# A change to a kernel

A Trainium2 kernel in Tile for eight cores. Each change is traced through the code before it is run; then its result is given, and at the end why.

## The inputs

From the reference program:

~~~python
kernel_name = 'mk_seq_preln_d1_jaxref_r4_ef8656'
~~~

The reference program's inputs, by name, type and shape, before any split over the cores:

~~~text
L0_attn_hidden_states: bfloat16 [1, 2048, 512]
L0_attn_in_proj_w: bfloat16 [512, 2576]
L0_attn_conv_w: bfloat16 [1536, 4]
L0_attn_conv_b: bfloat16 [1536]
L0_attn_dt_bias: bfloat16 [16]
L0_attn_A_log: bfloat16 [16]
L0_attn_D: bfloat16 [16]
L0_attn_norm_w: bfloat16 [1024]
L0_attn_out_proj_w: bfloat16 [1024, 512]
L0_attn_ln1_w: bfloat16 [512]
L0_attn_ln2_w: bfloat16 [512]
L0_attn_gate_w: bfloat16 [512, 2048]
L0_attn_up_w: bfloat16 [512, 2048]
L0_attn_down_w: bfloat16 [2048, 512]
L0_ffn_Wr: bfloat16 [512, 8]
L0_ffn_Wg: bfloat16 [8, 512, 352]
L0_ffn_Wu: bfloat16 [8, 512, 352]
L0_ffn_Wd: bfloat16 [8, 352, 512]
~~~

## The kernel

This version passes the check below. Parts that the changes do not touch are left out, as marked.

~~~python
import numpy as np
import ml_dtypes
import concourse.bass as bass
import concourse.tile as tile
from concourse import mybir
BF = mybir.dt.bfloat16
F32 = mybir.dt.float32
U32 = mybir.dt.uint32
AF = mybir.ActivationFunctionType
OP = mybir.AluOpType
AX = mybir.AxisListType
P = 128
NCORE = 8
GROUPS = [list(range(8))]
T = 256
D = 512
H = 16
EPS = 1e-5
NF = 22
A = "L0_attn_"
def input_shard_spec():
    return {}
def bc(ap, axis, n):
    ap = ap.unsqueeze(axis)
    shape = list(ap.shape)
    shape[axis] = n
    return ap.to_broadcast(shape)
def kernel(tc, ins, outs):
# ... lines 29 to 44 left out
    NC_ = const_np.shape[1]
# ... lines 46 to 58 left out
    with (
        tc.tile_pool(name="wts", bufs=1) as wp,
        tc.tile_pool(name="const", bufs=1) as cp,
        tc.tile_pool(name="act", bufs=1) as ap_,
        tc.tile_pool(name="wk", bufs=2) as wk,
        tc.tile_pool(name="ps", bufs=8, space=bass.MemoryType.PSUM) as pp,
    ):
        def bank(dt=F32):
            n = 512 if dt == F32 else 1024
            return pp.tile([P, n], dt, name="bank", tag="bank")
        pid = nc.sync.partition_id()
        x = ins[A + "hidden_states"][0]
        xt = cp.tile([P, 2, D], BF, name="xt")
        xh = cp.tile([3, D], BF, name="xh")
        rows = cp.tile([1, 72], BF, name="rows")
        const = cp.tile([P, NC_], BF, name="const")
        vrow = cp.tile([28, P], BF, name="vrow")
        wrow = cp.tile([12, 512], BF, name="wrow")
        selc = cp.tile([48, 1024], BF, name="selc")
        ident = const[:, 0:128]
        tri = const[:, 128:384].bitcast(F32)
        mneg = const[:, 384:512]
        swap = const[:, 512:640]
        sel48 = const[0:48, 640:656]
# ... lines 83 to 88 left out
        nc.scalar.dma_start(out=rows[:, 0:16], in_=ins[A + "dt_bias"][:].unsqueeze(0))
        nc.scalar.dma_start(out=rows[:, 16:32], in_=ins[A + "A_log"][:].unsqueeze(0))
        nc.scalar.dma_start(out=rows[:, 32:48], in_=ins[A + "D"][:].unsqueeze(0))
        nc.gpsimd.dma_start(out=wrow[:], in_=ins[A + "conv_w"].rearrange("(t p) k -> t (p k)", p=P))
        nc.gpsimd.dma_start(out=vrow[16:28, :], in_=ins[A + "conv_b"].rearrange("(t p) -> t p", p=P))
        nc.gpsimd.dma_start(out=vrow[4:8, :], in_=ins[A + "ln2_w"].rearrange("(k p) -> k p", p=P))
        nc.gpsimd.dma_start(out=vrow[8:16, :], in_=ins[A + "norm_w"].rearrange("(k p) -> k p", p=P))
        win_d = ins[A + "in_proj_w"].rearrange("(k p) n -> p k n", p=P)
        w_in = wp.tile([P, 4, 1552], BF, name="w_in", tag="WA")
        w_z = wp.tile([P, 4, 1024], BF, name="w_z", tag="WC")
# ... lines 99 to 102 left out
        wo = wp.tile([P, 8, D], BF, name="wo")
        nc.sync.dma_start(out=wo[:], in_=ins[A + "out_proj_w"].rearrange("(k p) n -> p k n", p=P))
        wgate = wp.tile([P, 4, 2048], BF, name="wgate")
        wup = wp.tile([P, 4, 2048], BF, name="wup")
        gd = ins[A + "gate_w"].rearrange("(k p) n -> p k n", p=P)
        ud = ins[A + "up_w"].rearrange("(k p) n -> p k n", p=P)
        for q in range(2):
# ... lines 110 to 112 left out
        wdown = wp.tile([P, 16, D], BF, name="wdown")
        nc.sync.dma_start(out=wdown[:], in_=ins[A + "down_w"].rearrange("(k p) n -> p k n", p=P))
        wr = cp.tile([P, 4, 8], BF, name="wr")
        nc.sync.dma_start(out=wr[:], in_=ins["L0_ffn_Wr"].rearrange("(k p) e -> p k e", p=P))
        st = cp.tile([P, 3, 6], F32, name="st")
        mv = cp.tile([P, 3, 2], F32, name="mv")
        mhalf = cp.tile([P, 3], F32, name="mhalf")
        sc1 = cp.tile([P, 3, 3], F32, name="sc1")
        ones_r = cp.tile([1, P], BF, name="ones_r")
        ones_f = cp.tile([P, P], F32, name="ones_f")
        ones_b = cp.tile([P, 1], BF, name="ones_b")
        warm = cp.tile([P, 4], F32, name="warm")
# ... lines 125 to 131 left out
        nc.vector.memset(mv[:], 1.0)
        for c in range(2):
            nc.vector.bn_stats(out=st[:, c], in_=xt[:, c])
        nc.vector.bn_stats(out=st[0:3, 2], in_=xh[:])
        for c in range(2):
            nc.vector.bn_aggr(out=mv[:, c], in_=st[:, c])
        nc.vector.bn_aggr(out=mv[0:3, 2], in_=st[0:3, 2])
        nc.vector.tensor_scalar(out=sc1[:, :, 0], in0=mv[:, :, 1], scalar1=1.0 + EPS,
                                scalar2=EPS * EPS, op0=OP.mult, op1=OP.add)
        nc.gpsimd.tensor_tensor(out=sc1[:, :, 0], in0=sc1[:, :, 0], in1=mhalf[:], op=OP.pow)
        ptv_ = bank(BF)
# ... lines 143 to 146 left out
        prow = bank()
        nc.tensor.matmul(prow[:, 0:72], lhsT=ones_r[:], rhs=rows[:], start=True, stop=True)
        vT = cp.tile([P, 76], F32, name="vT")
        bcr = cp.tile([P, 72], F32, name="bcr")
        nc.vector.tensor_copy(out=vT[:], in_=ptv_[:, 0:76])
        nc.vector.tensor_copy(out=bcr[:], in_=prow[:, 0:72])
        ln1, ln2, nw, cbf = vT[:, 0:4], vT[:, 4:8], vT[:, 8:16], vT[:, 16:28]
        cw = vT[:, 28:76].rearrange("p (k t) -> p k t", k=4)
        dtb, alog, dsk = bcr[:, 0:16], bcr[:, 16:32], bcr[:, 32:48]
        coret, iota = bcr[:, 48:64], bcr[:, 64:72]
        diag = ap_.tile([P, 12, 4, P], BF, name="diag", tag="bigA")
        ea = cp.tile([P, H], F32, name="ea")
# ... lines 159 to 162 left out
        nc.vector.tensor_tensor(out=sc1[0:3, 2, 0:1], in0=sc1[0:3, 2, 0:1], in1=coret[0:3, 8:9], op=OP.mult)
        ht = cp.tile([P, 2, D], BF, name="ht")
        hh = cp.tile([3, D], BF, name="hh")
        xn = cp.tile([P, 2, D], F32, name="xn")
# ... lines 167 to 169 left out
        nc.vector.tensor_scalar(out=hh[:], in0=xh[:], scalar1=mv[0:3, 2, 0:1],
                                scalar2=sc1[0:3, 2, 0:1], op0=OP.subtract, op1=OP.mult)
        hT = cp.tile([P, 4, 259], BF, name="hT")
        for c in range(2):
            pt = bank(BF)
            ptv = pt[:, 0:512].rearrange("p (k t) -> p k t", k=4)
# ... lines 176 to 179 left out
        pth = bank(BF)
        pthv = pth[:, 0:16].rearrange("p (k t) -> p k t", k=4)
# ... lines 182 to 184 left out
        for t in (2, 3):
            for k in range(4):
                nc.vector.tensor_scalar(out=diag[:, t, k], in0=ident, scalar1=cw[:, k, t:t + 1], scalar2=None,
                                        op0=OP.mult)
        for t in range(4, 12):
# ... lines 190 to 195 left out
        dt = cp.tile([P, 2, H], F32, name="dt")
        s_ = [cp.tile([P, 2, H], F32, name=f"sp{i}") for i in range(6)]
# ... lines 198 to 211 left out
        dA = cp.tile([P, 2, H], F32, name="dA")
        nc.vector.scalar_tensor_tensor(out=dA[:], in0=dt[:], scalar=-1.0, in1=bc(ea[:], 1, 2),
                                       op0=OP.mult, op1=OP.mult)
        pre = ap_.tile([P, 12, 259], BF, name="pre", tag="Q0")
        cact = ap_.tile([P, 12, T], BF, name="cact", tag="Q1")
        def in_proj(t):
            ps = bank()
            for k in range(4):
                nc.tensor.matmul(ps[:, 0:259], lhsT=w_in[:, k, t * P:(t + 1) * P], rhs=hT[:, k, :],
                                 start=(k == 0), stop=(k == 3))
            if t < 4 or t % 2 == 0:
                nc.scalar.copy(out=pre[:, t], in_=ps[:, 0:259])
            else:
                nc.vector.tensor_copy(out=pre[:, t], in_=ps[:, 0:259])
        def conv(t):
            pcv = bank()
            for k in range(4):
                nc.tensor.matmul(pcv[:, 0:T], lhsT=diag[:, t, k, :], rhs=pre[:, t, k:k + T],
                                 start=(k == 0), stop=(k == 3))
            nc.scalar.activation(out=cact[:, t], in_=pcv[:, 0:T], func=AF.Silu, bias=cbf[:, t:t + 1])
        in_proj(0)
        in_proj(1)
        for t in range(2, 4):
            in_proj(t)
            conv(t - 2)
        in_proj(4)
        conv(2)
        conv(3)
        in_proj(5)
# ... lines 241 to 244 left out
        dac = cp.tile([P, 2, H], F32, name="dac")
        tot = cp.tile([P, 2, H], F32, name="tot")
        nc.vector.tensor_copy(out=dac[:].rearrange("p c h -> p (c h)"), in_=pc[:, 0:32])
        nc.vector.tensor_copy(out=tot[:].rearrange("p c h -> p (c h)"), in_=pc[:, 32:64])
        dif = cp.tile([P, 2, H], F32, name="dif")
        nc.vector.tensor_tensor(out=dif[:], in0=tot[:], in1=dac[:], op=OP.subtract)
        ds = cp.tile([P, 2, H], F32, name="ds")
        nc.scalar.activation(out=ds[:], in_=dif[:], func=AF.Exp)
        dtd = cp.tile([P, 2, H], F32, name="dtd")
        nc.vector.tensor_tensor(out=dtd[:], in0=ds[:], in1=dt[:], op=OP.mult)
        totc = cp.tile([P, 2, 8], F32, name="totc")
        for hf in range(2):
# ... lines 257 to 259 left out
        cdec = cp.tile([P, 2, 8], F32, name="cdec")
        nc.scalar.activation(out=cdec[:], in_=totc[:], func=AF.Exp)
        xb_tok = ap_.tile([P, 2, 512], BF, name="xb_tok")
# ... lines 263 to 268 left out
        def heads(tile_, c):
            return tile_[:, c].rearrange("p (g j n) -> p g j n", g=4, j=4)
        def per_head(s, c):
            return bc(s[:, c].rearrange("p (g j) -> p g j", g=4), 3, 64)
        xdtd = ap_.tile([P, 2, 1024], BF, name="xdtd", tag="Q2")
        xdt = ap_.tile([P, 2, 1024], BF, name="xdt", tag="Q3")
        xD = ap_.tile([P, 2, 1024], BF, name="xD", tag="Q4")
        xvs = [bc(xb_tok[:, c, 0:256].rearrange("p (g n) -> p g n", g=4), 2, 4) for c in range(2)]
# ... lines 277 to 293 left out
        stA = ap_.tile([P, 8, 64], F32, name="stA", tag="ST")
        send = ap_.tile([P, 528], BF, name="send")
        nc.vector.tensor_copy(out=stA[:].rearrange("p k n -> p (k n)"), in_=pst[0][:])
        stmp = ap_.tile([P, 8, 64], F32, name="stmp", tag="SB")
# ... lines 298 to 301 left out
        recv = ap_.tile([P, 8, 528], BF, name="recv", tag="RA")
        zs = ap_.tile([P, 8, T], BF, name="zs", tag="Q5")
        mt = ap_.tile([P, 2, H, P], BF, name="mt", tag="MT")
        ed = ap_.tile([P, 8, T], BF, name="ed", tag="Q2")
        cs = ap_.tile([P, 8, T], BF, name="cs", tag="Q6")
        with tc.collective(replica_groups=GROUPS, shared_outs=[recv[:]], sems=1) as cc:
            inc = cc.remote_dma_broadcast_einops(recv[:], send[:], remote_sem=cc.sems[0],
                                                 repeat="R p f -> S p R f")
            for c in range(2):
                nc.gpsimd.tensor_tensor(out=heads(xD, c), in0=xvs[c],
                                        in1=bc(dsk.rearrange("p (g j) -> p g j", g=4), 3, 64), op=OP.mult)
            for k in range(8):
                nc.gpsimd.tensor_tensor(out=wo[:, k], in0=wo[:, k], in1=nw[:, k:k + 1].to_broadcast([P, D]),
                                        op=OP.mult)
            cc.wait_inc(cc.sems[0], inc, acquire=[recv[:]])
        d3 = cp.tile([P, 2, 3, H], BF, name="d3")
        r1 = cp.tile([P, 2, H], F32, name="r1")
        r2 = cp.tile([P, 2, H], F32, name="r2")
# ... lines 320 to 324 left out
        for c in range(2):
            nc.vector.tensor_tensor(out=heads(xdt, c), in0=xvs[c], in1=per_head(dt, c), op=OP.mult)
# ... lines 327 to 331 left out
        bsw = cp.tile([P, 2, T], BF, name="bsw")
# ... lines 333 to 335 left out
        pd = bank(BF)
# ... lines 337 to 339 left out
        dT = cp.tile([48, 2, P], BF, name="dT")
        dTn = cp.tile([48, 2, P], BF, name="dTn")
        nc.vector.tensor_copy(out=dT[:].rearrange("p c t -> p (c t)"), in_=pd[0:48, 0:256])
        nc.vector.tensor_scalar(out=dTn[:].rearrange("p c t -> p (c t)"), in0=pd[0:48, 0:256],
                                scalar1=-1.0, scalar2=None, op0=OP.mult)
# ... lines 345 to 358 left out
        def decay(c, un):
            gp, hf = un // 2, un % 2
            h0 = 8 * gp + hf
            ps = bank()
            psv = ps[:].rearrange("p (j q) -> p j q", j=4)
            for j in range(4):
                nc.tensor.matmul(psv[:, j], lhsT=bc(sel48[:, h0 + 2 * j], 1, P), rhs=dT[:, c],
                                 start=(j == 0), stop=False, skip_group_check=True)
            nc.tensor.matmul(psv, lhsT=dTn[:, c], rhs=bc(sel48[:, h0:h0 + 7:2], 2, P),
                             start=False, stop=False, skip_group_check=True)
            nc.tensor.matmul(psv, lhsT=ident, rhs=bc(mneg, 1, 4), start=False, stop=True,
                             skip_group_check=True)
            lx = wk.tile([P, 512], BF, name="lx", tag="bk", bufs=7)
            nc.scalar.activation(out=lx[:], in_=ps[:], func=AF.Exp)
            pg = bank()
            hs = slice(hf * 64, (hf + 1) * 64)
            for gl in range(2):
                g = 2 * gp + gl
                bt = cact[hs, 2 + gp] if gl == hf else bsw[hs, gp]
                nc.tensor.matmul(pg[:, gl * 256:(gl + 1) * 256].rearrange("p (a q) -> p a q", a=2),
                                 lhsT=bt[:, c * P:(c + 1) * P],
                                 rhs=cact[hs, 4 + 2 * g:6 + 2 * g, c * P:(c + 1) * P], start=True, stop=True,
                                 skip_group_check=True)
            nc.vector.tensor_tensor(out=mt[:, c, 4 * un:4 * un + 4].rearrange("p j q -> p (j q)"),
                                    in0=pg[:], in1=lx[:], op=OP.mult)
        def cscale(b):
            ps = bank()
            for i in range(2):
                t = 2 * b + i
                nc.tensor.matmul(ps[:, i * T:(i + 1) * T], lhsT=selc[:, t * P:(t + 1) * P],
                                 rhs=dT[:].rearrange("p c t -> p (c t)"), start=True, stop=True)
            nc.scalar.activation(out=ed[:, 2 * b:2 * b + 2].rearrange("p a t -> p (a t)"), in_=ps[:], func=AF.Exp)
            nc.vector.tensor_tensor(out=cs[:, 2 * b:2 * b + 2], in0=cact[:, 4 + 2 * b:6 + 2 * b],
                                    in1=ed[:, 2 * b:2 * b + 2], op=OP.mult)
        for g in range(4):
            decay(0, g)
            cscale(g)
        for g in range(4):
            decay(1, g)
        lm = cp.tile([P, 8, 8], F32, name="lm")
        nc.vector.tensor_tensor(out=lm[:], in0=recv[:, :, 512:528].bitcast(F32), in1=bc(coret[:, 0:8], 2, 8),
                                op=OP.mult)
        suf = cp.tile([P, 8, 8], F32, name="suf")
        nc.vector.memset(suf[:, 7], 0.0)
        for j in range(6, -1, -1):
            nc.vector.tensor_tensor(out=suf[:, j], in0=suf[:, j + 1], in1=lm[:, j + 1], op=OP.add)
        wgt = cp.tile([P, 8, 8], F32, name="wgt")
        nc.scalar.activation(out=wgt[:].rearrange("p a b -> p (a b)"), in_=suf[:].rearrange("p a b -> p (a b)"),
                             func=AF.Exp)
        nc.vector.tensor_tensor(out=wgt[:], in0=wgt[:], in1=bc(coret[:, 0:8], 2, 8), op=OP.mult)
        for j in range(8):
            eng = nc.gpsimd if j in (1, 4, 6) else nc.vector
            eng.tensor_tensor(out=recv[:, j, 0:512].rearrange("p (k n) -> p k n", k=8),
                              in0=recv[:, j, 0:512].rearrange("p (k n) -> p k n", k=8),
                              in1=bc(wgt[:, j], 2, 64), op=OP.mult)
        yz = ap_.tile([P, 8, T], BF, name="yz", tag="Q7")
        sq = ap_.tile([P, 8, T], BF, name="sq", tag="SQ")
        nc.vector.tensor_scalar(out=sc1[:, 0:2, 1], in0=mv[:, 0:2, 1], scalar1=EPS, scalar2=None, op0=OP.add)
        nc.gpsimd.tensor_tensor(out=sc1[:, 0:2, 1], in0=sc1[:, 0:2, 1], in1=mhalf[:, 0:2], op=OP.pow)
        for c in range(2):
            nc.gpsimd.tensor_scalar(out=xn[:, c], in0=xt[:, c], scalar1=mv[:, c, 0:1],
                                    scalar2=sc1[:, c, 1:2], op0=OP.subtract, op1=OP.mult)
        ybk = [[None, None], [None, None]]
        def y_diag(c):
            for b in range(2):
                py = bank()
                for i in range(4):
                    k = 4 * b + i
                    nc.tensor.matmul(py[:, i * P:(i + 1) * P], lhsT=xD[:, c, k * P:(k + 1) * P],
                                     rhs=ident, start=(i == 0), stop=False, skip_group_check=True)
                for i in range(4):
                    for f in range(2):
                        h = 8 * b + 2 * i + f
                        nc.tensor.matmul(py[f * 64:(f + 1) * 64, i * P:(i + 1) * P],
                                         lhsT=xdt[:, c, h * 64:(h + 1) * 64], rhs=mt[:, c, 8 * b + 4 * f + i],
                                         start=False, stop=False, skip_group_check=True)
                ybk[c][b] = py
        def y_off(c):
            cc_ = slice(c * P, (c + 1) * P)
            for b in range(2):
                py = ybk[c][b]
                for i in range(4):
                    for f in range(2):
                        t = 4 * b + i
                        fs = slice(f * 64, (f + 1) * 64)
                        nc.tensor.matmul(py[fs, i * P:(i + 1) * P], lhsT=prev[fs, c, t, :],
                                         rhs=cs[fs, t, cc_], start=False, stop=True, skip_group_check=True)
                nc.vector.tensor_tensor(out=yz[:, 4 * b:4 * b + 4, cc_],
                                        in0=py[:].rearrange("p (a t) -> p a t", a=4),
                                        in1=zs[:, 4 * b:4 * b + 4, cc_], op=OP.mult)
                nc.gpsimd.tensor_tensor(out=sq[:, 4 * b:4 * b + 4, cc_], in0=yz[:, 4 * b:4 * b + 4, cc_],
                                        in1=yz[:, 4 * b:4 * b + 4, cc_], op=OP.mult)
        y_diag(0)
        pp_ = bank()
        for j in range(8):
            nc.tensor.matmul(pp_[:], lhsT=ident, rhs=recv[:, j, 0:512], start=(j == 0), stop=(j == 7))
        prev = ap_.tile([P, 2, 8, 64], BF, name="prev")
        nc.scalar.copy(out=prev[:, 0].rearrange("p k n -> p (k n)"), in_=pp_[:])
        ptmp = ap_.tile([P, 8, 64], F32, name="ptmp", tag="SB")
        nc.vector.tensor_tensor(out=ptmp[:], in0=pp_[:].rearrange("p (k n) -> p k n", k=8),
                                in1=bc(cdec[:, 0], 2, 64), op=OP.mult)
        nc.vector.tensor_tensor(out=prev[:, 1], in0=ptmp[:], in1=stA[:], op=OP.add)
        y_diag(1)
        h1 = xn
        h2T = cp.tile([P, 2, 4, P], BF, name="h2T")
        xh1 = xn
        for c in range(2):
            y_off(c)
# ... lines 467 to 474 left out
            rs = wk.tile([P, 4], F32, name="rs")
# ... lines 476 to 480 left out
            junk = wk.tile([P, D], BF, name="junk", tag="bk", bufs=7)
# ... lines 482 to 485 left out
            h2 = wk.tile([P, D], BF, name="h2", tag="bk", bufs=7)
            nc.vector.tensor_scalar(out=h2[:], in0=h1[:, c], scalar1=rs[:, 2:3], scalar2=None, op0=OP.mult)
            pt = bank(BF)
# ... lines 489 to 492 left out
            nc.gpsimd.tensor_tensor(out=xh1[:, c], in0=h1[:, c], in1=xt[:, c], op=OP.add)
        fa = ap_.tile([P, 2, 16, P], BF, name="fa", tag="MT")
        def wsl(w, k, f):
            return w[k][:, f * P:(f + 1) * P] if isinstance(w, list) else w[:, k, f * P:(f + 1) * P]
        def gate_up(c, b, wgt_, wut_, rhs, nt, dst, scale=None):
            pg = bank()
            pu = bank()
            for i in range(nt):
                f = b * 4 + i
                for k in range(4):
                    nc.tensor.matmul(pg[:, i * P:(i + 1) * P], lhsT=wsl(wgt_, k, f),
                                     rhs=rhs[:, k], start=(k == 0), stop=(k == 3))
            sg = wk.tile([P, 512], BF, name="sg", tag="bk", bufs=7)
            nc.scalar.activation(out=sg[:, 0:nt * P], in_=pg[:, 0:nt * P], func=AF.Silu)
            for i in range(nt):
                f = b * 4 + i
                for k in range(4):
                    nc.tensor.matmul(pu[:, i * P:(i + 1) * P], lhsT=wsl(wut_, k, f),
                                     rhs=rhs[:, k], start=(k == 0), stop=(k == 3))
            if scale is None:
                nc.vector.tensor_tensor(out=dst, in0=pu[:, 0:nt * P], in1=sg[:, 0:nt * P], op=OP.mult)
            else:
                pcb = bank()
                for i in range(nt):
                    f = b * 4 + i
                    nc.tensor.matmul(pcb[:, i * P:(i + 1) * P], lhsT=sele[:, f * P:(f + 1) * P], rhs=scale,
                                     start=True, stop=True)
                su = wk.tile([P, 512], BF, name="su", tag="bk", bufs=7)
                nc.vector.tensor_tensor(out=su[:, 0:nt * P], in0=pu[:, 0:nt * P], in1=sg[:, 0:nt * P], op=OP.mult)
                nc.vector.tensor_tensor(out=dst, in0=pcb[:, 0:nt * P], in1=su[:, 0:nt * P], op=OP.mult)
        sele = ap_.tile([8, NF * P], BF, name="sele", tag="SQ")
        nc.sync.dma_start(out=sele[:], in_=sele_d[:, :])
        wg, wu = [], []
        for q in range(4):
            for i, (nm, lst) in enumerate((("Wg", wg), ("Wu", wu))):
                w = ap_.tile([P, 8, 352], BF, name=f"{nm}{q}", tag=f"Q{(0, 2, 3, 4, 1, 6, 5, 7)[2 * q + i]}")
# ... lines 529 to 531 left out
        wdd = ins["L0_ffn_Wd"][:, :, :].rearrange("e i n -> (e i) n").rearrange("(k p) n -> p k n", p=P)
        wds = []
        for i, (tg, n) in enumerate((("WA", 8), ("WB", 8), ("WC", 6))):
            w = wp.tile([P, n, D], BF, name=f"wd{i}", tag=tg)
            nc.sync.dma_start(out=w[:], in_=wdd[:, 8 * i:8 * i + n])
            wds.append(w)
        x2 = xn
        xnT = cp.tile([P, 2, 4, P], BF, name="xnT")
        cT = cp.tile([8, 2, P], BF, name="cT")
        for c in range(2):
            for b in range(4):
                gate_up(c, b, wgate, wup, h2T[:, c], 4, fa[:, c, 4 * b:4 * b + 4].rearrange("p f t -> p (f t)"))
# ... lines 544 to 547 left out
            s6 = wk.tile([P, 6], F32, name="s6")
            m2 = wk.tile([P, 4], F32, name="m2")
# ... lines 550 to 553 left out
            xn2 = wk.tile([P, D], BF, name="xn2", tag="bk", bufs=7)
            nc.vector.tensor_scalar(out=xn2[:], in0=x2[:, c], scalar1=m2[:, 0:1], scalar2=m2[:, 2:3],
                                    op0=OP.subtract, op1=OP.mult)
            pt = bank(BF)
# ... lines 558 to 561 left out
            pr_ = bank()
            for k in range(4):
                nc.tensor.matmul(pr_[:, 0:8], lhsT=xnT[:, c, k], rhs=wr[:, k], start=(k == 0), stop=(k == 3))
            lg = wk.tile([P, 8], F32, name="lg")
            top = wk.tile([P, 8], F32, name="top")
            idx = wk.tile([P, 8], U32, name="idx")
            idf = wk.tile([P, 2], F32, name="idf")
            pb = wk.tile([P, 4], F32, name="pb")
            oh = wk.tile([P, 2, 8], F32, name="oh")
            cmb = wk.tile([P, 8], BF, name="cmb")
# ... lines 572 to 585 left out
            ptc = bank(BF)
            nc.tensor.transpose(out=ptc[0:8, 0:P], in_=cmb[:], identity=ident)
            nc.vector.tensor_copy(out=cT[:, c], in_=ptc[0:8, 0:P])
        hm = ap_.tile([P, 2, NF, P], BF, name="hm", tag="bigA")
        for c in range(2):
            for b in range(6):
                nt = 4 if b < 5 else 2
                gate_up(c, b, wg, wu, xnT[:, c], nt,
                        hm[:, c, 4 * b:4 * b + nt].rearrange("p f t -> p (f t)"), scale=cT[:, c])
        every_ = [ap_.tile([P, 8, D], BF, name=f"every{c}", tag=("RA", "MT")[c]) for c in range(2)]
        fin = ap_.tile([P, 2, D], BF, name="fin", tag="ST")
        for c in range(2):
            pf = bank()
            for k in range(NF):
                nc.tensor.matmul(pf[:], lhsT=hm[:, c, k], rhs=wds[k // 8][:, k % 8], start=(k == 0), stop=(k == NF - 1))
            nc.vector.tensor_tensor(out=fin[:, c], in0=pf[:], in1=x2[:, c], op=OP.add)
            with tc.collective(replica_groups=GROUPS, shared_outs=[every_[c][:]], sems=1) as cc:
# ... lines 603 to 608 left out
~~~

## The check

Each version is built for the chip and then run in the instruction-level simulator with its race detector on. The run must end, and the outputs must be finite and agree with the reference within bounds. A version can fail by a data race, a semaphore race, a deadlock, NaN or inf, wrong values, a read of memory that it has not written, or a refusal by the build. The simulator fills memory that was never written with NaN and refuses most reads of bytes that still belong to an earlier tile. Tile gives a tile its slot at its first write; tiles of one tag take their slots in the order in which the code first writes them, while other ready work may be reordered; a deadlock over slots is found when the kernel is built. The race detector takes semaphore waits and drains, with what follows from them, as order. Queue order serves between TensorE's matmuls and transposes, except in the row-tile case below; on another engine it does not order a compute instruction's write after an earlier compute instruction's read, whatever the distance. It also counts as data races, when nothing orders them, two engines on one PSUM bank and 32-partition quadrant, reads included; two matmuls from different row tiles of one tiling mode into one bank and quadrant; and two Pool instructions in which different Q7 cores both read or both write the same 16 partitions, the cores being counted from each operand's start partition. A wait on an engine's compute instruction covers its earlier compute instructions. Most reads of SBUF or PSUM bytes last written under another tensor's name are refused, padding included.

## Change 1, to the kernel above

~~~diff
--- before.py
+++ after.py
@@ -1,3 +1,4 @@
+from contextlib import ExitStack
 import numpy as np
 import ml_dtypes
 import concourse.bass as bass
@@ -62,10 +63,13 @@
         tc.tile_pool(name="act", bufs=1) as ap_,
         tc.tile_pool(name="wk", bufs=2) as wk,
         tc.tile_pool(name="ps", bufs=8, space=bass.MemoryType.PSUM) as pp,
+        ExitStack() as ordered,
     ):
         def bank(dt=F32):
             n = 512 if dt == F32 else 1024
             return pp.tile([P, n], dt, name="bank", tag="bank")
+        ET = mybir.EngineType
+        ordered.enter_context(tc.manual_schedule(engines={ET.PE, ET.DVE, ET.Activation, ET.Pool, ET.SP}))
         pid = nc.sync.partition_id()
         x = ins[A + "hidden_states"][0]
         xt = cp.tile([P, 2, D], BF, name="xt")
@@ -86,13 +90,13 @@
         nc.sync.dma_start(out=rows[:, 48:72], in_=core_d[bass.ds(pid, 1), :])
         nc.scalar.dma_start(out=const[:], in_=const_d[:, :])
         nc.scalar.dma_start(out=vrow[0:4, :], in_=ins[A + "ln1_w"].rearrange("(k p) -> k p", p=P))
+        nc.gpsimd.dma_start(out=wrow[:], in_=ins[A + "conv_w"].rearrange("(t p) k -> t (p k)", p=P))
+        nc.gpsimd.dma_start(out=vrow[4:8, :], in_=ins[A + "ln2_w"].rearrange("(k p) -> k p", p=P))
+        nc.gpsimd.dma_start(out=vrow[8:16, :], in_=ins[A + "norm_w"].rearrange("(k p) -> k p", p=P))
+        nc.scalar.dma_start(out=vrow[16:28, :], in_=ins[A + "conv_b"].rearrange("(t p) -> t p", p=P))
         nc.scalar.dma_start(out=rows[:, 0:16], in_=ins[A + "dt_bias"][:].unsqueeze(0))
         nc.scalar.dma_start(out=rows[:, 16:32], in_=ins[A + "A_log"][:].unsqueeze(0))
         nc.scalar.dma_start(out=rows[:, 32:48], in_=ins[A + "D"][:].unsqueeze(0))
-        nc.gpsimd.dma_start(out=wrow[:], in_=ins[A + "conv_w"].rearrange("(t p) k -> t (p k)", p=P))
-        nc.gpsimd.dma_start(out=vrow[16:28, :], in_=ins[A + "conv_b"].rearrange("(t p) -> t p", p=P))
-        nc.gpsimd.dma_start(out=vrow[4:8, :], in_=ins[A + "ln2_w"].rearrange("(k p) -> k p", p=P))
-        nc.gpsimd.dma_start(out=vrow[8:16, :], in_=ins[A + "norm_w"].rearrange("(k p) -> k p", p=P))
         win_d = ins[A + "in_proj_w"].rearrange("(k p) n -> p k n", p=P)
         w_in = wp.tile([P, 4, 1552], BF, name="w_in", tag="WA")
         w_z = wp.tile([P, 4, 1024], BF, name="w_z", tag="WC")
@@ -106,14 +110,13 @@
         wup = wp.tile([P, 4, 2048], BF, name="wup")
         gd = ins[A + "gate_w"].rearrange("(k p) n -> p k n", p=P)
         ud = ins[A + "up_w"].rearrange("(k p) n -> p k n", p=P)
-        for q in range(2):
+        def load_ffn(q):
             s = slice(q * 1024, (q + 1) * 1024)
             nc.sync.dma_start(out=wgate[:, :, s], in_=gd[:, :, s])
             nc.sync.dma_start(out=wup[:, :, s], in_=ud[:, :, s])
+        load_ffn(0)
         wdown = wp.tile([P, 16, D], BF, name="wdown")
-        nc.sync.dma_start(out=wdown[:], in_=ins[A + "down_w"].rearrange("(k p) n -> p k n", p=P))
         wr = cp.tile([P, 4, 8], BF, name="wr")
-        nc.sync.dma_start(out=wr[:], in_=ins["L0_ffn_Wr"].rearrange("(k p) e -> p k e", p=P))
         st = cp.tile([P, 3, 6], F32, name="st")
         mv = cp.tile([P, 3, 2], F32, name="mv")
         mhalf = cp.tile([P, 3], F32, name="mhalf")
@@ -129,16 +132,22 @@
         nc.gpsimd.memset(ones_f[:], 1.0)
         nc.gpsimd.memset(ones_b[:], 1.0)
         nc.vector.memset(ones_r[:], 1.0)
-        nc.vector.memset(mv[:], 1.0)
+        lm = cp.tile([P, 16, 8], F32, name="lm")
+        nc.vector.memset(lm[:], 0.0)
+        def stats(sl, src):
+            nc.vector.bn_stats(out=st[sl], in_=src)
         for c in range(2):
             nc.vector.bn_stats(out=st[:, c], in_=xt[:, c])
+        for c in range(2):
+            nc.vector.bn_aggr(out=mv[:, c], in_=st[:, c])
+        nc.vector.tensor_scalar(out=sc1[:, 0:2, 0], in0=mv[:, 0:2, 1], scalar1=1.0 + EPS,
+                                scalar2=EPS * EPS, op0=OP.mult, op1=OP.add)
+        nc.gpsimd.tensor_tensor(out=sc1[:, 0:2, 0], in0=sc1[:, 0:2, 0], in1=mhalf[:, 0:2], op=OP.pow)
         nc.vector.bn_stats(out=st[0:3, 2], in_=xh[:])
-        for c in range(2):
-            nc.vector.bn_aggr(out=mv[:, c], in_=st[:, c])
         nc.vector.bn_aggr(out=mv[0:3, 2], in_=st[0:3, 2])
-        nc.vector.tensor_scalar(out=sc1[:, :, 0], in0=mv[:, :, 1], scalar1=1.0 + EPS,
+        nc.vector.tensor_scalar(out=sc1[0:3, 2, 0:1], in0=mv[0:3, 2, 1:2], scalar1=1.0 + EPS,
                                 scalar2=EPS * EPS, op0=OP.mult, op1=OP.add)
-        nc.gpsimd.tensor_tensor(out=sc1[:, :, 0], in0=sc1[:, :, 0], in1=mhalf[:], op=OP.pow)
+        nc.gpsimd.tensor_tensor(out=sc1[0:3, 2, 0:1], in0=sc1[0:3, 2, 0:1], in1=mhalf[0:3, 0:1], op=OP.pow)
         ptv_ = bank(BF)
         nc.tensor.transpose(out=ptv_[:, 0:28], in_=vrow[:], identity=ident[0:28, 0:28])
         for k in range(4):
@@ -148,8 +157,8 @@
         nc.tensor.matmul(prow[:, 0:72], lhsT=ones_r[:], rhs=rows[:], start=True, stop=True)
         vT = cp.tile([P, 76], F32, name="vT")
         bcr = cp.tile([P, 72], F32, name="bcr")
-        nc.vector.tensor_copy(out=vT[:], in_=ptv_[:, 0:76])
-        nc.vector.tensor_copy(out=bcr[:], in_=prow[:, 0:72])
+        nc.scalar.copy(out=vT[:], in_=ptv_[:, 0:76])
+        nc.scalar.copy(out=bcr[:], in_=prow[:, 0:72])
         ln1, ln2, nw, cbf = vT[:, 0:4], vT[:, 4:8], vT[:, 8:16], vT[:, 16:28]
         cw = vT[:, 28:76].rearrange("p (k t) -> p k t", k=4)
         dtb, alog, dsk = bcr[:, 0:16], bcr[:, 16:32], bcr[:, 32:48]
@@ -160,33 +169,31 @@
         for t in (0, 1):
             for k in range(4):
                 nc.scalar.activation(out=diag[:, t, k], in_=ident, func=AF.Copy, scale=cw[:, k, t:t + 1])
-        nc.vector.tensor_tensor(out=sc1[0:3, 2, 0:1], in0=sc1[0:3, 2, 0:1], in1=coret[0:3, 8:9], op=OP.mult)
         ht = cp.tile([P, 2, D], BF, name="ht")
         hh = cp.tile([3, D], BF, name="hh")
         xn = cp.tile([P, 2, D], F32, name="xn")
         for c in range(2):
             nc.vector.tensor_scalar(out=ht[:, c], in0=xt[:, c], scalar1=mv[:, c, 0:1],
                                     scalar2=sc1[:, c, 0:1], op0=OP.subtract, op1=OP.mult)
+        nc.vector.tensor_tensor(out=sc1[0:3, 2, 0:1], in0=sc1[0:3, 2, 0:1], in1=coret[0:3, 8:9], op=OP.mult)
         nc.vector.tensor_scalar(out=hh[:], in0=xh[:], scalar1=mv[0:3, 2, 0:1],
                                 scalar2=sc1[0:3, 2, 0:1], op0=OP.subtract, op1=OP.mult)
         hT = cp.tile([P, 4, 259], BF, name="hT")
-        for c in range(2):
-            pt = bank(BF)
-            ptv = pt[:, 0:512].rearrange("p (k t) -> p k t", k=4)
+        pts = [bank(BF) for c in range(3)]
+        for c in range(2):
+            ptv = pts[c][:, 0:512].rearrange("p (k t) -> p k t", k=4)
             for k in range(4):
                 nc.tensor.transpose(out=ptv[:, k, :], in_=ht[:, c, k * P:(k + 1) * P], identity=ident)
             nc.vector.tensor_tensor(out=hT[:, :, 3 + c * P:3 + (c + 1) * P], in0=ptv,
                                     in1=bc(ln1, 2, P), op=OP.mult)
-        pth = bank(BF)
-        pthv = pth[:, 0:16].rearrange("p (k t) -> p k t", k=4)
+        pthv = pts[2][:, 0:16].rearrange("p (k t) -> p k t", k=4)
         for k in range(4):
             nc.tensor.transpose(out=pthv[:, k, 0:3], in_=hh[:, k * P:(k + 1) * P], identity=ident[0:3, 0:3])
         nc.vector.tensor_tensor(out=hT[:, :, 0:3], in0=pthv[:, :, 0:3], in1=bc(ln1, 2, 3), op=OP.mult)
-        for t in (2, 3):
-            for k in range(4):
-                nc.vector.tensor_scalar(out=diag[:, t, k], in0=ident, scalar1=cw[:, k, t:t + 1], scalar2=None,
-                                        op0=OP.mult)
-        for t in range(4, 12):
+        recv = ap_.tile([P, 8, 528], BF, name="recv", tag="RA")
+        exchange = ExitStack()
+        cc = exchange.enter_context(tc.collective(replica_groups=GROUPS, shared_outs=[recv[:]], sems=1))
+        for t in range(2, 12):
             nc.gpsimd.tensor_tensor(out=diag[:, t], in0=bc(ident, 1, 4), in1=bc(cw[:, :, t], 2, P), op=OP.mult)
         pdt = bank()
         for c in range(2):
@@ -219,7 +226,7 @@
             for k in range(4):
                 nc.tensor.matmul(ps[:, 0:259], lhsT=w_in[:, k, t * P:(t + 1) * P], rhs=hT[:, k, :],
                                  start=(k == 0), stop=(k == 3))
-            if t < 4 or t % 2 == 0:
+            if t < 6 or t % 2 == 0:
                 nc.scalar.copy(out=pre[:, t], in_=ps[:, 0:259])
             else:
                 nc.vector.tensor_copy(out=pre[:, t], in_=ps[:, 0:259])
@@ -231,13 +238,14 @@
             nc.scalar.activation(out=cact[:, t], in_=pcv[:, 0:T], func=AF.Silu, bias=cbf[:, t:t + 1])
         in_proj(0)
         in_proj(1)
-        for t in range(2, 4):
-            in_proj(t)
-            conv(t - 2)
+        in_proj(2)
+        conv(0)
+        in_proj(3)
+        conv(1)
         in_proj(4)
         conv(2)
+        in_proj(5)
         conv(3)
-        in_proj(5)
         pc = bank()
         dA2 = dA[:].rearrange("p c h -> p (c h)")
         nc.tensor.matmul(pc[:, 0:32], lhsT=tri, rhs=dA2, start=True, stop=True)
@@ -299,21 +307,24 @@
         nc.vector.tensor_tensor(out=send[:, 0:512], in0=stmp[:].rearrange("p k n -> p (k n)"),
                                 in1=pst[1][:], op=OP.add)
         nc.vector.tensor_tensor(out=send[:, 512:528].bitcast(F32), in0=totc[:, 0], in1=totc[:, 1], op=OP.add)
-        recv = ap_.tile([P, 8, 528], BF, name="recv", tag="RA")
         zs = ap_.tile([P, 8, T], BF, name="zs", tag="Q5")
         mt = ap_.tile([P, 2, H, P], BF, name="mt", tag="MT")
         ed = ap_.tile([P, 8, T], BF, name="ed", tag="Q2")
         cs = ap_.tile([P, 8, T], BF, name="cs", tag="Q6")
-        with tc.collective(replica_groups=GROUPS, shared_outs=[recv[:]], sems=1) as cc:
-            inc = cc.remote_dma_broadcast_einops(recv[:], send[:], remote_sem=cc.sems[0],
-                                                 repeat="R p f -> S p R f")
-            for c in range(2):
-                nc.gpsimd.tensor_tensor(out=heads(xD, c), in0=xvs[c],
-                                        in1=bc(dsk.rearrange("p (g j) -> p g j", g=4), 3, 64), op=OP.mult)
-            for k in range(8):
-                nc.gpsimd.tensor_tensor(out=wo[:, k], in0=wo[:, k], in1=nw[:, k:k + 1].to_broadcast([P, D]),
-                                        op=OP.mult)
-            cc.wait_inc(cc.sems[0], inc, acquire=[recv[:]])
+        inc = cc.remote_dma_broadcast_einops(recv[:], send[:], remote_sem=cc.sems[0],
+                                             repeat="R p f -> S p R f")
+        nc.gpsimd.memset(wgate[:, 0, 1024:1026], 0.0)
+        load_ffn(1)
+        nc.sync.dma_start(out=wdown[:], in_=ins[A + "down_w"].rearrange("(k p) n -> p k n", p=P))
+        nc.sync.dma_start(out=wr[:], in_=ins["L0_ffn_Wr"].rearrange("(k p) e -> p k e", p=P))
+        for c in range(2):
+            nc.gpsimd.tensor_tensor(out=heads(xD, c), in0=xvs[c],
+                                    in1=bc(dsk.rearrange("p (g j) -> p g j", g=4), 3, 64), op=OP.mult)
+        nc.vector.tensor_scalar(out=sc1[:, 0:2, 1], in0=mv[:, 0:2, 1], scalar1=EPS, scalar2=None, op0=OP.add)
+        nc.gpsimd.tensor_tensor(out=sc1[:, 0:2, 1], in0=sc1[:, 0:2, 1], in1=mhalf[:, 0:2], op=OP.pow)
+        for k in range(4):
+            nc.gpsimd.tensor_tensor(out=wo[:, k], in0=wo[:, k], in1=nw[:, k:k + 1].to_broadcast([P, D]),
+                                    op=OP.mult)
         d3 = cp.tile([P, 2, 3, H], BF, name="d3")
         r1 = cp.tile([P, 2, H], F32, name="r1")
         r2 = cp.tile([P, 2, H], F32, name="r2")
@@ -322,8 +333,6 @@
         nc.vector.tensor_copy(out=d3[:, :, 1], in_=r1[:])
         nc.vector.tensor_tensor(out=r2[:], in0=r1[:], in1=d3[:, :, 1], op=OP.subtract)
         nc.vector.tensor_copy(out=d3[:, :, 2], in_=r2[:])
-        for c in range(2):
-            nc.vector.tensor_tensor(out=heads(xdt, c), in0=xvs[c], in1=per_head(dt, c), op=OP.mult)
         in_proj(8)
         conv(6)
         pbs = bank()
@@ -338,10 +347,9 @@
             nc.tensor.transpose(out=pd[0:48, c * P:(c + 1) * P],
                                 in_=d3[:, c].rearrange("p s h -> p (s h)"), identity=ident)
         dT = cp.tile([48, 2, P], BF, name="dT")
-        dTn = cp.tile([48, 2, P], BF, name="dTn")
         nc.vector.tensor_copy(out=dT[:].rearrange("p c t -> p (c t)"), in_=pd[0:48, 0:256])
-        nc.vector.tensor_scalar(out=dTn[:].rearrange("p c t -> p (c t)"), in0=pd[0:48, 0:256],
-                                scalar1=-1.0, scalar2=None, op0=OP.mult)
+        for c in range(2):
+            nc.vector.tensor_tensor(out=heads(xdt, c), in0=xvs[c], in1=per_head(dt, c), op=OP.mult)
         in_proj(10)
         conv(8)
         in_proj(11)
@@ -356,18 +364,22 @@
             nc.scalar.activation(out=zs[:, 2 * b:2 * b + 2].rearrange("p a t -> p (a t)"), in_=ps[:], func=AF.Silu)
             if b < 2:
                 conv(10 + b)
+        dbank = {}
+        def decay_init(c, un):
+            gp, hf = un // 2, un % 2
+            h0 = 8 * gp + hf
+            ps = bank()
+            nc.vector.tensor_tensor(out=ps[:].rearrange("p (j q) -> p j q", j=4), in0=bc(mneg, 1, 4),
+                                    in1=bc(dac[:, c, h0:h0 + 7:2], 2, P), op=OP.subtract)
+            dbank[c, un] = ps
         def decay(c, un):
             gp, hf = un // 2, un % 2
             h0 = 8 * gp + hf
-            ps = bank()
+            ps = dbank.pop((c, un))
             psv = ps[:].rearrange("p (j q) -> p j q", j=4)
             for j in range(4):
                 nc.tensor.matmul(psv[:, j], lhsT=bc(sel48[:, h0 + 2 * j], 1, P), rhs=dT[:, c],
-                                 start=(j == 0), stop=False, skip_group_check=True)
-            nc.tensor.matmul(psv, lhsT=dTn[:, c], rhs=bc(sel48[:, h0:h0 + 7:2], 2, P),
-                             start=False, stop=False, skip_group_check=True)
-            nc.tensor.matmul(psv, lhsT=ident, rhs=bc(mneg, 1, 4), start=False, stop=True,
-                             skip_group_check=True)
+                                 start=False, stop=(j == 3), skip_group_check=True)
             lx = wk.tile([P, 512], BF, name="lx", tag="bk", bufs=7)
             nc.scalar.activation(out=lx[:], in_=ps[:], func=AF.Exp)
             pg = bank()
@@ -390,34 +402,35 @@
             nc.scalar.activation(out=ed[:, 2 * b:2 * b + 2].rearrange("p a t -> p (a t)"), in_=ps[:], func=AF.Exp)
             nc.vector.tensor_tensor(out=cs[:, 2 * b:2 * b + 2], in0=cact[:, 4 + 2 * b:6 + 2 * b],
                                     in1=ed[:, 2 * b:2 * b + 2], op=OP.mult)
-        for g in range(4):
-            decay(0, g)
-            cscale(g)
-        for g in range(4):
-            decay(1, g)
-        lm = cp.tile([P, 8, 8], F32, name="lm")
-        nc.vector.tensor_tensor(out=lm[:], in0=recv[:, :, 512:528].bitcast(F32), in1=bc(coret[:, 0:8], 2, 8),
-                                op=OP.mult)
-        suf = cp.tile([P, 8, 8], F32, name="suf")
-        nc.vector.memset(suf[:, 7], 0.0)
-        for j in range(6, -1, -1):
-            nc.vector.tensor_tensor(out=suf[:, j], in0=suf[:, j + 1], in1=lm[:, j + 1], op=OP.add)
+        prev = ap_.tile([P, 2, 8, 64], BF, name="prev")
         wgt = cp.tile([P, 8, 8], F32, name="wgt")
-        nc.scalar.activation(out=wgt[:].rearrange("p a b -> p (a b)"), in_=suf[:].rearrange("p a b -> p (a b)"),
-                             func=AF.Exp)
-        nc.vector.tensor_tensor(out=wgt[:], in0=wgt[:], in1=bc(coret[:, 0:8], 2, 8), op=OP.mult)
-        for j in range(8):
-            eng = nc.gpsimd if j in (1, 4, 6) else nc.vector
-            eng.tensor_tensor(out=recv[:, j, 0:512].rearrange("p (k n) -> p k n", k=8),
-                              in0=recv[:, j, 0:512].rearrange("p (k n) -> p k n", k=8),
-                              in1=bc(wgt[:, j], 2, 64), op=OP.mult)
+        suf = cp.tile([P, 3, 16, 8], F32, name="suf")
+        nc.vector.memset(suf[:], 0.0)
+        def weigh():
+            nc.vector.tensor_tensor(out=lm[:, 0:8], in0=recv[:, :, 512:528].bitcast(F32),
+                                    in1=bc(coret[:, 0:8], 2, 8), op=OP.mult)
+            nc.vector.tensor_tensor(out=suf[:, 0, 0:8], in0=lm[:, 1:9], in1=lm[:, 2:10], op=OP.add)
+            nc.vector.tensor_tensor(out=suf[:, 1, 0:8], in0=suf[:, 0, 0:8], in1=suf[:, 0, 2:10], op=OP.add)
+            nc.vector.tensor_tensor(out=suf[:, 2, 0:8], in0=suf[:, 1, 0:8], in1=suf[:, 1, 4:12], op=OP.add)
+            nc.scalar.activation(out=wgt[:], in_=suf[:, 2, 0:8], func=AF.Exp)
+            nc.vector.tensor_tensor(out=wgt[:], in0=wgt[:], in1=bc(coret[:, 0:8], 2, 8), op=OP.mult)
+            for j in range(8):
+                eng = nc.gpsimd if j in (1, 4, 6) else nc.vector
+                eng.tensor_tensor(out=recv[:, j, 0:512].rearrange("p (k n) -> p k n", k=8),
+                                  in0=recv[:, j, 0:512].rearrange("p (k n) -> p k n", k=8),
+                                  in1=bc(wgt[:, j], 2, 64), op=OP.mult)
+        def entering():
+            pp_ = bank()
+            order = (0, 2, 3, 1, 5, 7, 4, 6)
+            for i, j in enumerate(order):
+                nc.tensor.matmul(pp_[:], lhsT=ident, rhs=recv[:, j, 0:512], start=(i == 0), stop=(i == 7))
+            nc.scalar.copy(out=prev[:, 0].rearrange("p k n -> p (k n)"), in_=pp_[:])
+            ptmp = ap_.tile([P, 8, 64], F32, name="ptmp", tag="SB")
+            nc.vector.tensor_tensor(out=ptmp[:], in0=pp_[:].rearrange("p (k n) -> p k n", k=8),
+                                    in1=bc(cdec[:, 0], 2, 64), op=OP.mult)
+            nc.vector.tensor_tensor(out=prev[:, 1], in0=ptmp[:], in1=stA[:], op=OP.add)
         yz = ap_.tile([P, 8, T], BF, name="yz", tag="Q7")
         sq = ap_.tile([P, 8, T], BF, name="sq", tag="SQ")
-        nc.vector.tensor_scalar(out=sc1[:, 0:2, 1], in0=mv[:, 0:2, 1], scalar1=EPS, scalar2=None, op0=OP.add)
-        nc.gpsimd.tensor_tensor(out=sc1[:, 0:2, 1], in0=sc1[:, 0:2, 1], in1=mhalf[:, 0:2], op=OP.pow)
-        for c in range(2):
-            nc.gpsimd.tensor_scalar(out=xn[:, c], in0=xt[:, c], scalar1=mv[:, c, 0:1],
-                                    scalar2=sc1[:, c, 1:2], op0=OP.subtract, op1=OP.mult)
         ybk = [[None, None], [None, None]]
         def y_diag(c):
             for b in range(2):
@@ -446,24 +459,36 @@
                 nc.vector.tensor_tensor(out=yz[:, 4 * b:4 * b + 4, cc_],
                                         in0=py[:].rearrange("p (a t) -> p a t", a=4),
                                         in1=zs[:, 4 * b:4 * b + 4, cc_], op=OP.mult)
-                nc.gpsimd.tensor_tensor(out=sq[:, 4 * b:4 * b + 4, cc_], in0=yz[:, 4 * b:4 * b + 4, cc_],
-                                        in1=yz[:, 4 * b:4 * b + 4, cc_], op=OP.mult)
+                nc.scalar.activation(out=sq[:, 4 * b:4 * b + 4, cc_], in_=yz[:, 4 * b:4 * b + 4, cc_],
+                                     func=AF.Square)
+        units = [(c, un) for c in range(2) for un in range(4)]
+        decay_init(*units[0])
+        decay_init(*units[1])
+        for i in range(4):
+            decay(*units[i])
+            decay_init(*units[i + 2])
+            cscale(i)
+        for k in range(4, 8):
+            nc.gpsimd.tensor_tensor(out=wo[:, k], in0=wo[:, k], in1=nw[:, k:k + 1].to_broadcast([P, D]),
+                                    op=OP.mult)
+        cc.wait_inc(cc.sems[0], inc, acquire=[recv[:]])
+        exchange.close()
+        for c in range(2):
+            nc.gpsimd.tensor_scalar(out=xn[:, c], in0=xt[:, c], scalar1=mv[:, c, 0:1],
+                                    scalar2=sc1[:, c, 1:2], op0=OP.subtract, op1=OP.mult)
+        for i in range(4, 6):
+            decay(*units[i])
+            decay_init(*units[i + 2])
         y_diag(0)
-        pp_ = bank()
-        for j in range(8):
-            nc.tensor.matmul(pp_[:], lhsT=ident, rhs=recv[:, j, 0:512], start=(j == 0), stop=(j == 7))
-        prev = ap_.tile([P, 2, 8, 64], BF, name="prev")
-        nc.scalar.copy(out=prev[:, 0].rearrange("p k n -> p (k n)"), in_=pp_[:])
-        ptmp = ap_.tile([P, 8, 64], F32, name="ptmp", tag="SB")
-        nc.vector.tensor_tensor(out=ptmp[:], in0=pp_[:].rearrange("p (k n) -> p k n", k=8),
-                                in1=bc(cdec[:, 0], 2, 64), op=OP.mult)
-        nc.vector.tensor_tensor(out=prev[:, 1], in0=ptmp[:], in1=stA[:], op=OP.add)
+        weigh()
+        for i in range(6, 8):
+            decay(*units[i])
         y_diag(1)
+        entering()
         h1 = xn
         h2T = cp.tile([P, 2, 4, P], BF, name="h2T")
         xh1 = xn
-        for c in range(2):
-            y_off(c)
+        def out_proj(c):
             po = bank()
             pss = bank()
             for k in range(8):
@@ -485,12 +510,19 @@
             nc.gpsimd.tensor_tensor(out=rs[:, 2:3], in0=rs[:, 2:3], in1=mhalf[:, 0:1], op=OP.pow)
             h2 = wk.tile([P, D], BF, name="h2", tag="bk", bufs=7)
             nc.vector.tensor_scalar(out=h2[:], in0=h1[:, c], scalar1=rs[:, 2:3], scalar2=None, op0=OP.mult)
+            nc.gpsimd.tensor_tensor(out=xh1[:, c], in0=h1[:, c], in1=xt[:, c], op=OP.add)
+            return h2
+        def transpose_h2(c, h2):
             pt = bank(BF)
             ptv = pt[:, 0:512].rearrange("p (k t) -> p k t", k=4)
             for k in range(4):
                 nc.tensor.transpose(out=ptv[:, k, :], in_=h2[:, k * P:(k + 1) * P], identity=ident)
             nc.vector.tensor_tensor(out=h2T[:, c], in0=ptv, in1=bc(ln2, 2, P), op=OP.mult)
-            nc.gpsimd.tensor_tensor(out=xh1[:, c], in0=h1[:, c], in1=xt[:, c], op=OP.add)
+        y_off(0)
+        y_off(1)
+        h2s = [out_proj(0)]
+        h2s.append(out_proj(1))
+        transpose_h2(0, h2s[0])
         fa = ap_.tile([P, 2, 16, P], BF, name="fa", tag="MT")
         def wsl(w, k, f):
             return w[k][:, f * P:(f + 1) * P] if isinstance(w, list) else w[:, k, f * P:(f + 1) * P]
@@ -538,9 +570,11 @@
         x2 = xn
         xnT = cp.tile([P, 2, 4, P], BF, name="xnT")
         cT = cp.tile([8, 2, P], BF, name="cT")
-        for c in range(2):
-            for b in range(4):
-                gate_up(c, b, wgate, wup, h2T[:, c], 4, fa[:, c, 4 * b:4 * b + 4].rearrange("p f t -> p (f t)"))
+        x2 = xn
+        xnT = cp.tile([P, 2, 4, P], BF, name="xnT")
+        cT = cp.tile([8, 2, P], BF, name="cT")
+        xn2s, cmbs = {}, {}
+        def down(c):
             pdn = bank()
             for k in range(16):
                 nc.tensor.matmul(pdn[:], lhsT=fa[:, c, k], rhs=wdown[:, k], start=(k == 0), stop=(k == 15))
@@ -551,14 +585,17 @@
             nc.vector.bn_aggr(out=m2[:, 0:2], in_=s6[:])
             nc.vector.tensor_scalar(out=m2[:, 2:3], in0=m2[:, 1:2], scalar1=EPS, scalar2=None, op0=OP.add)
             nc.gpsimd.tensor_tensor(out=m2[:, 2:3], in0=m2[:, 2:3], in1=mhalf[:, 0:1], op=OP.pow)
-            xn2 = wk.tile([P, D], BF, name="xn2", tag="bk", bufs=7)
+            xn2s[c] = xn2 = wk.tile([P, D], BF, name="xn2", tag="bk", bufs=7)
             nc.vector.tensor_scalar(out=xn2[:], in0=x2[:, c], scalar1=m2[:, 0:1], scalar2=m2[:, 2:3],
                                     op0=OP.subtract, op1=OP.mult)
+        def transpose_x2(c):
+            xn2 = xn2s[c]
             pt = bank(BF)
             ptv = pt[:, 0:512].rearrange("p (k t) -> p k t", k=4)
             for k in range(4):
                 nc.tensor.transpose(out=ptv[:, k, :], in_=xn2[:, k * P:(k + 1) * P], identity=ident)
             nc.vector.tensor_copy(out=xnT[:, c], in_=ptv)
+        def route(c):
             pr_ = bank()
             for k in range(4):
                 nc.tensor.matmul(pr_[:, 0:8], lhsT=xnT[:, c, k], rhs=wr[:, k], start=(k == 0), stop=(k == 3))
@@ -568,7 +605,7 @@
             idf = wk.tile([P, 2], F32, name="idf")
             pb = wk.tile([P, 4], F32, name="pb")
             oh = wk.tile([P, 2, 8], F32, name="oh")
-            cmb = wk.tile([P, 8], BF, name="cmb")
+            cmbs[c] = cmb = wk.tile([P, 8], BF, name="cmb")
             nc.vector.tensor_copy(out=lg[:], in_=pr_[:, 0:8])
             nc.vector.max(out=top[:], in_=lg[:])
             nc.vector.max_index(out=idx[:], in_max=top[:], in_values=lg[:])
@@ -583,22 +620,52 @@
                 nc.vector.tensor_scalar(out=oh[:, i], in0=iota, scalar1=idf[:, i:i + 1],
                                         scalar2=pb[:, 2 + i:3 + i], op0=OP.is_equal, op1=OP.mult)
             nc.vector.tensor_tensor(out=cmb[:], in0=oh[:, 0], in1=oh[:, 1], op=OP.add)
+        def combine(c):
+            cmb = cmbs[c]
             ptc = bank(BF)
             nc.tensor.transpose(out=ptc[0:8, 0:P], in_=cmb[:], identity=ident)
             nc.vector.tensor_copy(out=cT[:, c], in_=ptc[0:8, 0:P])
+        def ffn(c, b):
+            gate_up(c, b, wgate, wup, h2T[:, c], 4, fa[:, c, 4 * b:4 * b + 4].rearrange("p f t -> p (f t)"))
         hm = ap_.tile([P, 2, NF, P], BF, name="hm", tag="bigA")
-        for c in range(2):
-            for b in range(6):
-                nt = 4 if b < 5 else 2
-                gate_up(c, b, wg, wu, xnT[:, c], nt,
-                        hm[:, c, 4 * b:4 * b + nt].rearrange("p f t -> p (f t)"), scale=cT[:, c])
+        def moe(c, b):
+            nt = 4 if b < 5 else 2
+            gate_up(c, b, wg, wu, xnT[:, c], nt,
+                    hm[:, c, 4 * b:4 * b + nt].rearrange("p f t -> p (f t)"), scale=cT[:, c])
         every_ = [ap_.tile([P, 8, D], BF, name=f"every{c}", tag=("RA", "MT")[c]) for c in range(2)]
         fin = ap_.tile([P, 2, D], BF, name="fin", tag="ST")
-        for c in range(2):
+        def moe_down(c):
             pf = bank()
             for k in range(NF):
                 nc.tensor.matmul(pf[:], lhsT=hm[:, c, k], rhs=wds[k // 8][:, k % 8], start=(k == 0), stop=(k == NF - 1))
             nc.vector.tensor_tensor(out=fin[:, c], in0=pf[:], in1=x2[:, c], op=OP.add)
+        ffn(0, 0)
+        transpose_h2(1, h2s[1])
+        for b in range(1, 4):
+            ffn(0, b)
+        down(0)
+        ffn(1, 0)
+        ffn(1, 1)
+        transpose_x2(0)
+        ffn(1, 2)
+        route(0)
+        ffn(1, 3)
+        combine(0)
+        down(1)
+        moe(0, 0)
+        moe(0, 1)
+        transpose_x2(1)
+        moe(0, 2)
+        route(1)
+        moe(0, 3)
+        moe(0, 4)
+        combine(1)
+        moe(0, 5)
+        moe_down(0)
+        for b in range(6):
+            moe(1, b)
+        moe_down(1)
+        for c in range(2):
             with tc.collective(replica_groups=GROUPS, shared_outs=[every_[c][:]], sems=1) as cc:
                 inc = cc.remote_dma_broadcast_einops(every_[c][:], fin[:, c], remote_sem=cc.sems[0],
                                                      repeat="R p f -> S p R f")
~~~

### Trace

1. Hunks in order.
- `ExitStack` import, and `tc.manual_schedule` over five engines: each queue takes code order.
- Small loads reordered: `vrow[16:28]` moves to the scalar queue.
- `load_ffn(0)` early; `load_ffn(1)`, `wdown` and `wr` loads later.
- `mv` memset removed. `lm` becomes [P,16,8] and is zeroed. Statistics are split into columns 0:2 and `[0:3, 2]`.
- `vT` and `bcr` are copied by ScalarE. `pts` is three banks. `diag` 2 and 3 move to Pool.
- `recv` and its collective open early; the wait and close come after the fourth `decay`.
- `in_proj`/`conv` order changes. `dTn` is removed.
- `decay_init` seeds a bank from VectorE; `decay` has four matmuls into it, all `start=False`.
- `weigh` and `entering` replace the serial suffix sum. `sq` comes from ScalarE `Square`.
- The tail is split into `out_proj`, `transpose_h2`, `down`, `transpose_x2`, `route`, `combine`, `ffn`, `moe`, `moe_down`. `x2`, `xnT`, `cT` are declared twice.

2. Without the `mv` memset, does anything read unwritten partitions of column 2? The reads are `mv[0:3, 2, 1:2]`, `mv[0:3, 2, 0:1]`, and `sc1[0:3, 2, 0:1]`; the others use 0:2. `bn_aggr(out=mv[0:3, 2]...)` writes the three partitions. Closed.

3. Is the suffix sum right? `lm[8:16]` stays zero. Level 0: s0[j] = lm[j+1]+lm[j+2] for j 0..7, zeros above. Level 1: s1[j] = s0[j]+s0[j+2] = lm[j+1..j+4]; for j=6 it reads s0[8], zero from `memset(suf[:], 0.0)`, and lm[9], lm[10] are zero too. Level 2 adds s1[j+4], giving lm[j+1..j+8]. j=0 gives lm[1..7]; j=7 gives 0. This equals the old loop, and every index is below 16. Closed.

4. Does the early collective let `recv` be read too soon? `recv` is read in `weigh` and `entering`, both after `cc.wait_inc(cc.sems[0], inc, acquire=[recv[:]])` and `exchange.close()`. `send` is filled before the broadcast. The two later collectives open after the close. Closed.

5. Does `load_ffn(1)` collide with `memset(wgate[:, 0, 1024:1026])`? The DMA rewrites those bytes, and the tile dependency orders it after the memset. The readers, `ffn` with f of 8 and more, come later. `wr` is read first in `route(0)`. Closed.

6. Does fixed order starve a slot? For `bk` (7 slots): two `h2` tiles are live across `ffn(0, 0)`, which needs one `sg`, then `transpose_h2(1, ...)` frees the second. `xn2` of token block 0 is read after two `sg`. Banks: at `y_diag(0)` inits 6 and 7 plus two `py` are live; `decay(1, 2)` adds one `pg`, `y_diag(1)` two more `py`. No more than eight. The duplicate `xnT` and `cT` are never written in their first declaration, so they take no slot. Closed.

7. The seed. `decay_init` runs `nc.vector.tensor_tensor(out=ps[:]..., in0=bc(mneg, 1, 4), in1=bc(dac[:, c, h0:h0+7:2], 2, P), op=OP.subtract)`. Shapes are [P,4,128] on both inputs, both in SBUF, output fp32 PSUM: legal. The value mneg − dac[s] is what the removed `dTn` and `mneg` matmuls added. Algebra agrees, if the following matmuls add.

8. Do they add? `decay` issues `start=False, stop=(j == 3)` for j 0..3; none has `start=True`. The Trainium skill's PSUM page says a matmul without the first flag adds where the written bit is set and overwrites where clear, that VectorE writes neither set nor clear the bits, and that the only safe seed value is 0. The seed here is not 0. The result rests on what the slot's previous TensorE user left.

9. What do previous users leave? A start clears the bits of the whole 2 KiB bank in the written quadrants.
- `in_proj`: start at k=0 over 0:259. Bits set 0..258, clear 259..511.
- `conv`: start over 0:256. Clear 256..511.
- `pg`: two `start=True` halves. The second clears the first half, leaving 0..255 clear.
- `cscale`: the same, 0..255 clear.
- bf16 transposes clear the bank and set none of their own bits.
- A finished `decay` bank has all 512 columns set.

10. First trip by slots, if the eight slots rotate. Before unit 0 the visible tail is `in_proj(11)`, then `conv(9)` in the unprinted lines (inferred from the pattern), then four gate banks with `conv(10)`, `conv(11)` between. Eight allocations back from the first init is `in_proj(11)`: columns 259..511 are clear. Then j=0 and j=1 (0..255) add; j=2 (256..383) adds on 3 columns and overwrites 125; j=3 overwrites all 128. In those columns `ps` is dac[q] only: −dac[s] and the mask are gone.

11. Middle trips, numbering init 0 as n: init1 n+1, pg0 n+2, init2 n+3, cscale0 n+4, pg1 n+5, init3 n+6, cscale1 n+7, pg2 n+8, init4 n+9, cscale2 n+10, pg3 n+11, init5 n+12. init4 falls on init1's slot, with all bits set, and is right. init5 falls on cscale0's slot: 0..255 clear, so heads j=0,1 lose the seed. Last: pg5 n+16, init7 n+17 on init4's slot, right. init6 at n+15 falls on cscale1's slot, wrong.

12. Could another slot policy rescue all eight seeds? A different free order would have to give every seed a bank whose last user covered all 512 columns in one group. At the first two inits no decay bank exists yet, and the printed `conv` and `in_proj` users all leave clear columns. The gate matmuls are left out, so their bits are not known from the print. No printed line starts a covering group before a seed.

13. Is the damage finite? The overwritten columns hold exp(dac[q]), with dac a sum of `dA` = −dt·ea, so not large. Every column was written by VectorE or TensorE, so no unwritten bytes are read. The mask loss lets later tokens into `mt` through `pg`, and `y_diag` takes those into `py`. No error would be raised, as the PSUM page warns.

14. Remaining places. `sq` by ScalarE `Square` reads `yz` in SBUF: legal. `y_off` adds onto TensorE-started columns whose bits are set by the covering `y_diag` identity matmuls. `entering` starts at i=0 and covers 512 columns. `wo` scaling of k 4..7 precedes `out_proj`. Nothing further.

15. Weighing: the slot, collective and suffix places close. The non-zero VectorE seed under matmuls without a start does not: on banks last used by partial or half-restarted groups it is overwritten. The forecast is finite but wrong outputs, with the remaining doubt in the left-out gate lines and the slot policy.

Verdict before the run: it gives wrong values (chance of passing: 17 in 100).

### Result

The version was refused by the build.

~~~text
ValueError: Not enough space for pool "wk" with 7.6875 kb per partition, max_allocated=0 in MemoryType.SB. There was 6.9375 kb per partition left
Pool allocated at kernel.py:74
~~~

## Trying a fix

The message says that pool wk needs 7.6875 kb per partition and finds 6.9375, so 768 bytes are missing. The wk tags are unchanged: seven 1024-byte "bk" buffers and 704 bytes of padded small tiles. The pools opened before it grew: lm from 256 to 512 bytes, suf from 256 to 1536, while dTn gave back 512, a net 1024. The suf declaration set it off. The scan reads ten rows of lm, ten of level 0 and twelve of level 1; level 2 can overwrite dead level 0. Two 12-row planes and ten lm rows return 960 bytes and keep the scan. Step 8 found a second fault, the non-zero seed; it is mended too: a covering start matmul of the mask sets the bits, then VectorE subtracts dac.

~~~diff
--- before.py
+++ after.py
@@ -133,5 +133,5 @@
         nc.gpsimd.memset(ones_b[:], 1.0)
         nc.vector.memset(ones_r[:], 1.0)
-        lm = cp.tile([P, 16, 8], F32, name="lm")
+        lm = cp.tile([P, 10, 8], F32, name="lm")
         nc.vector.memset(lm[:], 0.0)
         def stats(sl, src):
@@ -370,6 +370,9 @@
             h0 = 8 * gp + hf
             ps = bank()
-            nc.vector.tensor_tensor(out=ps[:].rearrange("p (j q) -> p j q", j=4), in0=bc(mneg, 1, 4),
-                                    in1=bc(dac[:, c, h0:h0 + 7:2], 2, P), op=OP.subtract)
+            psv = ps[:].rearrange("p (j q) -> p j q", j=4)
+            nc.tensor.matmul(psv, lhsT=ident, rhs=bc(mneg, 1, 4), start=True, stop=True,
+                             skip_group_check=True)
+            nc.vector.tensor_tensor(out=psv, in0=psv, in1=bc(dac[:, c, h0:h0 + 7:2], 2, P),
+                                    op=OP.subtract)
             dbank[c, un] = ps
         def decay(c, un):
@@ -405,5 +408,5 @@
         prev = ap_.tile([P, 2, 8, 64], BF, name="prev")
         wgt = cp.tile([P, 8, 8], F32, name="wgt")
-        suf = cp.tile([P, 3, 16, 8], F32, name="suf")
+        suf = cp.tile([P, 2, 12, 8], F32, name="suf")
         nc.vector.memset(suf[:], 0.0)
         def weigh():
@@ -412,6 +415,6 @@
             nc.vector.tensor_tensor(out=suf[:, 0, 0:8], in0=lm[:, 1:9], in1=lm[:, 2:10], op=OP.add)
             nc.vector.tensor_tensor(out=suf[:, 1, 0:8], in0=suf[:, 0, 0:8], in1=suf[:, 0, 2:10], op=OP.add)
-            nc.vector.tensor_tensor(out=suf[:, 2, 0:8], in0=suf[:, 1, 0:8], in1=suf[:, 1, 4:12], op=OP.add)
-            nc.scalar.activation(out=wgt[:], in_=suf[:, 2, 0:8], func=AF.Exp)
+            nc.vector.tensor_tensor(out=suf[:, 0, 0:8], in0=suf[:, 1, 0:8], in1=suf[:, 1, 4:12], op=OP.add)
+            nc.scalar.activation(out=wgt[:], in_=suf[:, 0, 0:8], func=AF.Exp)
             nc.vector.tensor_tensor(out=wgt[:], in0=wgt[:], in1=bc(coret[:, 0:8], 2, 8), op=OP.mult)
             for j in range(8):
~~~

Returning 960 bytes leaves wk 7.875 kb against 7.6875, a spare of 192 bytes. Rows 8 to 11 of both planes stay zero, so the suffix sums hold. The start matmul covers 512 columns, sets every bit, and Tile orders the subtraction between it and the four adding matmuls. Bank order is unchanged. The build stopped before scheduling, so a deadlock over slots, a race around the early collective or a fault in left-out lines may still show. Chance of passing: 66 in 100.

The patched version passed the check.

The run confirms that 960 bytes returned make `wk` fit, and the patch cures that fault; the patched version was not run on a chip. `lm` is read at nine rows, not "ten": 1 to 9. That the seed was "a second fault" is not proven. The seed's hunk gives up the seed by VectorE alone and adds eight matmuls.

## Why change 1 failed

All SBUF pools are held at once, and each tag costs its largest tile times its slots, so one pool's growth is refused at a later pool. The Trainium skill's SBUF page gives about 208 KiB usable. Before the change, 256 B were spare if nothing else grew, and the repeated `xnT` and `cT` share their tags. A seed under matmuls without a start rests on the bits left in its bank.

On a chip. The build refuses this version, so no program exists and nothing reaches a chip.

The trace in hindsight. No step added up space. Step 1 noted "`lm` becomes [P,16,8]", and step 3 used the new `suf` only for its indices. Step 6, "Does fixed order starve a slot?", counted slots and banks, not bytes. It also miscounted the live `h2` tiles: `transpose_h2(0, h2s[0])` reads the first one before `ffn(0, 0)`, so only the second is live across it. Its conclusion on slots still holds.

The printed tiles, padded to 32 B and with `const` at only its 656 visible columns, give 86144 B (`wts`), 29600 B (`const`) and 89984 B (`act`). With `wk` at 7872 B that is 213600 B, against about 212,800 B: over before any left-out tile.

The wrong values that steps 10 to 13 and 15 forecast were not observed. The build stopped first, and the patched version seeds its banks under a covering start, so its pass does not decide the matter. Step 11's strict rotation of eight slots was assumed, and step 12 drew its conclusion while the gate matmuls were unknown. Step 8's reading of the PSUM page stands. By the same page the patched version's four matmuls add onto the seed, as the covering start has set the bits of all 512 columns.

To carry over. When a change enlarges tiles in a kernel whose pools nearly fill SBUF, even by a kilobyte net, add every pool in bytes, taking each tag at its largest tile times its slots and padded to 32 B, before tracing values.
